# A change to a kernel

A Trainium2 kernel in raw Bass. Each change is traced through the code before it is run; then its result is given, and at the end why.

## The inputs

From the reference program:

~~~python
kernel_name = 'mk_perceiver_d2_seqx_r2_2bd3a8'
~~~

The reference program's inputs, by name, type and shape:

~~~text
x: float32 [4, 128, 512]
ctx_1024: float32 [4, 2048, 512]
mask_BxS2_bk0: bool [4, 2048]
L0_xattn_ln_x_w: float32 [512]
L0_xattn_ln_x_b: float32 [512]
L0_xattn_ln_l_w: float32 [512]
L0_xattn_ln_l_b: float32 [512]
L0_xattn_Wq: float32 [512, 512]
L0_xattn_Wkv: float32 [512, 1024]
L0_xattn_q_scale: float32 [64]
L0_xattn_k_scale: float32 [64]
L0_xattn_Wo: float32 [512, 512]
L0_xattn_ln_o_w: float32 [512]
L0_xattn_ln_o_b: float32 [512]
L0_attn_W_qkv: float32 [512, 1536]
L0_attn_b_qkv: float32 [1536]
L0_attn_W_proj: float32 [512, 512]
L0_attn_b_proj: float32 [512]
L0_attn_qn_w: float32 [32]
L0_attn_kn_w: float32 [32]
L0_ffn_W_r: float32 [512, 512]
L0_ffn_W_k: float32 [512, 512]
L0_ffn_W_v: float32 [512, 512]
L0_ffn_mu_r: float32 [512]
L0_ffn_mu_k: float32 [512]
L1_xattn_wq: float32 [512, 512]
L1_xattn_wk: float32 [512, 512]
L1_xattn_wv: float32 [512, 512]
L1_xattn_wo: float32 [512, 512]
L1_attn_wq: float32 [512, 512]
L1_attn_wk: float32 [512, 512]
L1_attn_wv: float32 [512, 512]
L1_attn_wproj: float32 [512, 512]
L1_attn_g_rms: float32 [32]
L1_ffn_gate_w: float32 [8, 512]
L1_ffn_w1: float32 [8, 512, 2048]
L1_ffn_b1: float32 [8, 2048]
L1_ffn_w2: float32 [8, 2048, 512]
L1_ffn_b2: float32 [8, 512]
~~~

## The kernel

This version passes the check below. Parts that the changes do not touch are left out, as marked.

~~~python
import numpy as np
import concourse.bass as bass
from concourse import mybir
from contextlib import ExitStack
f32 = mybir.dt.float32
f32r = mybir.dt.float32r
bf16 = mybir.dt.bfloat16
u8 = mybir.dt.uint8
i32 = mybir.dt.int32
ALU = mybir.AluOpType
ACT = mybir.ActivationFunctionType
AX = mybir.AxisListType
P = 128
B, N, D = 4, 128, 512
S = 2048
KT = D // P
T = B * N
CT = S // P
LN_EPS = 1e-5
NEG = -1.0e30
GROUPS = D // P
class Cross:
    def __init__(self, layer, heads, latent_keys):
        self.layer, self.H = layer, heads
        self.d = D // heads
        self.hpg = heads // GROUPS
        self.NT = CT + (1 if latent_keys else 0)
        self.keys = self.NT * P
        self.halves = [(0, 1024), (1024, self.keys)]
        self.NQ = -(-self.NT // 4)
        self.nA = (self.NQ + 1) // 2
        self.nD = self.NQ // 2
        self.splits = 4 if layer == 0 else 8
    def quad(self, q):
        return range(4 * q, min(4 * q + 4, self.NT))
HEADS, HD = 16, 32
E, F = 8, 2048
CH = F // 512
FT = F // P
TMAX = T // P + E - 1
X0 = Cross(0, 8, True)
X1 = Cross(1, 16, False)
def tile_steps(eng, nt, body):
    for s in (-2, -1, 0):
        body(s, s)
    with eng.Fori(0, 6) as j:
        for u in (1, 2):
            body(j * 2 + u, u)
    for s in range(13, nt + 1):
        body(s, s)
def head_steps(eng, hpg, body):
    for u in range(hpg):
        body(0, u, u == 0)
    with eng.Fori(1, GROUPS) as g:
        for u in range(hpg):
            body(g, u, False)
def perceiver(nc, a, out):
    top = ExitStack()
    with top:
        def sb(name, shape, dt=f32, ctx=top):
            return ctx.enter_context(nc.sbuf_tensor(name, shape, dt))
        def sem(name):
            return top.enter_context(nc.semaphore(name))
        x_dram = nc.dram_tensor("x_spill", [B, N, D], f32).ap()
        z = sb("z", [P, B, D])
        zT = sb("zT", [P, KT, B, N + 1])
        QT = sb("QT", [P, GROUPS, T])
# ... lines 68 to 74 left out
        ps = top.enter_context(nc.psum_tensor("ps", [P, 8, 512], f32))
        def bank(k, w=512):
            return ps[:, k, 0:w]
# ... lines 78 to 88 left out
        V = sb("V", [P, X0.NT * D], f32, cross)
        SM = sb("SM", [P, 2 * X0.keys], f32, cross)
        PT = sb("PT", [P, 2, 512], f32, cross)
# ... lines 92 to 97 left out
        pmax = sb("pmax", [P, 8], f32, cross)
# ... lines 99 to 116 left out
        def vbuf(k):
            return V[:, k * 2048:(k + 1) * 2048]
# ... lines 119 to 158 left out
        DT = sb("DT", [P, B, P], f32r, moe)
# ... lines 160 to 178 left out
        ex = sb("ex", [P, B, E], f32, moe)
        gate = sb("gate", [P, B], f32, moe)
        pos = sb("pos", [P, B], f32, moe)
        nblk = sb("nblk", [P, E], f32, moe)
# ... lines 183 to 194 left out
            def __init__(self, part):
                self.part = part
            def __missing__(self, name):
                self[name] = sem(f"{self.part}_{name}")
                return self[name]
        xs = {0: Signals("x0"), 1: Signals("x1")}
        xc = Signals("xc")
        tiles, heads_ = B * X0.NT, B * X0.H
        first_adds = dict(x_ld0=B * CT // 2 * 16, x_ld1=B * CT // 2 * 16, t_done=B * CT, zh_ready=tiles, zl_ready=tiles, k_done=tiles, v_done=tiles,
                          kn_ready=tiles, kt_done=tiles, kh_ready=tiles, kl_ready=tiles, v_ready=tiles, qm_ready=heads_, s_done=2 * heads_,
                          s_taken=2 * heads_, nb_ready=heads_, exp_done=heads_, pt_done=heads_ * X0.NQ, ev_a=heads_ * X0.nA, ev_d=heads_ * X0.nD,
                          av_done=heads_ * X0.NQ, ao_done=B)
        def at(X, name, v):
            return xc[name], v + X.layer * first_adds[name]
        outs = sem("outs")
        ln = Signals("ln")
        ms = Signals("self")
        per = dict(qkv_pe=12, qkv_out=12, sq=4, ss=5, nm=1, qk_ready=4, qkt_pe=8, qt_out=4, kt_out=4, qm=4, s_pe=4, s_out=4, e_out=4,
                   pt_pe=16, pt_a=8, pt_d=8, av_pe=4, ao=4, aot_pe=4, aot_a=2, aot_d=2, y_pe=4, x_att=4)
        fs = Signals("ff")
        ws = Signals("selfw")
        es = Signals("moe")
# ... lines 217 to 220 left out
        def _(sp):
            s = xs[0]
            sp.dma_start(x_st, a["x"].rearrange("b n d -> n b d")).then_inc(s["x_in"], 16)
            for dst, src in ((lnw2, a["L0_xattn_ln_l_w"]), (lnb2, a["L0_xattn_ln_l_b"]), (qsc, a["L0_xattn_q_scale"]),
                             (ksc, a["L0_xattn_k_scale"]), (lnw[:, :], a["L0_xattn_ln_x_w"]), (lnb[:, :], a["L0_xattn_ln_x_b"])):
                sp.dma_start(dst, src.rearrange("(o n) -> o n", o=1).partition_broadcast(P)).then_inc(s["x_in"], 16)
            sp.dma_start(wq_st, a["L0_xattn_Wq"].rearrange("(k p) n -> p k n", p=P)).then_inc(s["w_in"], 16)
            sp.dma_start(kvw, a["L0_xattn_Wkv"].rearrange("(k p) n -> p k n", p=P)).then_inc(s["w_in"], 16)
            def context(X, s):
                ctx = a["ctx_1024"].rearrange("b s d -> (b s) d")
                with sp.Fori(0, B) as b:
                    row = sp.snap(b * S)
                    sp.wait_ge(*at(X, "ao_done", b))
                    sp.wait_ge(s["w_split"], X.splits)
                    def load(i, rep):
                        tile = ctx[bass.ds(sp.snap(row + i * P), P), :]
                        if rep >= 2:
                            if X.layer == 0:
                                sp.wait_ge(s["z_norm"], b * CT + i - 1)
                            else:
                                sp.wait_ge(*at(X, "t_done", b * CT + i - 1))
                        sp.dma_start(xin[rep % 2], tile).then_inc(xc[f"x_ld{rep % 2}"], 16)
                    load(0, 0)
                    load(1, 1)
                    with sp.Fori(1, CT // 2) as j:
                        load(j * 2, 2)
                        load(j * 2 + 1, 3)
            def project_in(X, s, wo):
                sp.wait_ge(*at(X, "ao_done", B))
                sp.dma_start(wq_st, wo).then_inc(s["wo_in"], 16)
                if X.layer == 0:
                    sp.dma_start(lnw2, a["L0_xattn_ln_o_w"].rearrange("(o n) -> o n", o=1).partition_broadcast(P)).then_inc(s["wo_in"], 16)
                    sp.dma_start(lnb2, a["L0_xattn_ln_o_b"].rearrange("(o n) -> o n", o=1).partition_broadcast(P)).then_inc(s["wo_in"], 16)
                    sp.dma_start(x_st, a["x"].rearrange("b n d -> n b d")).then_inc(s["wo_in"], 16)
            context(X0, s)
            project_in(X0, s, a["L0_xattn_Wo"].rearrange("(k p) n -> p k n", p=P))
            def row(v):
                return v.rearrange("(o n) -> o n", o=1).partition_broadcast(P)
            def native(w):
                return w.rearrange("(t p) n -> p t n", p=P)
# ... lines 261 to 272 left out
            s = xs[1]
            sp.wait_ge(fs["x_ff"], B)
            sp.dma_start(x_dram.rearrange("b n d -> n b d"), x[:, :, :]).then_inc(spill, 16)
            sp.wait_ge(spill, 16)
            sp.wait_ge(ln["z"], 3 * B)
            sp.dma_start(wq_st, native(a["L1_xattn_wq"])).then_inc(s["w_in"], 16)
            for n, w in enumerate(("L1_xattn_wk", "L1_xattn_wv")):
                sp.dma_start(kv_st[n], native(a[w])).then_inc(s["w_in"], 16)
            context(X1, s)
            sp.wait_ge(*at(X1, "ao_done", B))
            sp.dma_start(wq_st, native(a["L1_xattn_wo"])).then_inc(s["wo_in"], 16)
            sp.dma_start(x_st, x_dram.rearrange("b n d -> n b d")).then_inc(s["wo_in"], 16)
            m = mi[1]
            sp.wait_ge(xs[1]["x_done"], B)
            for n, w in enumerate(("L1_attn_wq", "L1_attn_wk", "L1_attn_wv")):
                sp.dma_start(wst[:, n], native(a[w])).then_inc(ws["w_in"], 16)
            sp.dma_start(wffT[:, 0], native(a["L1_attn_wproj"])).then_inc(ws["w_in"], 16)
            sp.dma_start(gains[:, 0, :], row(a["L1_attn_g_rms"])).then_inc(m["p_in"], 16)
            sp.dma_start(gains[:, 1, :], row(a["L1_attn_g_rms"])).then_inc(m["p_in"], 16)
# ... lines 292 to 296 left out
            blocks = sp.value_load(tab[0:1, TMAX:TMAX + 1], min_val=1, max_val=TMAX)
            w1 = a["L1_ffn_w1"].rearrange("e (k p) f -> e p k f", p=P)
            w2 = a["L1_ffn_w2"].rearrange("e (f p) n -> e p f n", p=P)
            with sp.Fori(0, blocks) as t:
                e = sp.value_load(tab[0:1, bass.ds(t, 1)], min_val=0, max_val=E - 1)
                for c in range(CH):
                    sp.wait_ge(es["ring_free"], t * CH + c + 1)
                    sp.dma_start(w1r[:, c], w1[e, :, :, c * 512:(c + 1) * 512]).then_inc(es[f"w1_in{c}"], 16)
                    sp.dma_start(w2r[:, c], w2[e, :, c * KT:(c + 1) * KT, :]).then_inc(es[f"w2_in{c}"], 16)
                sp.wait_ge(es["y_out"], t)
                sp.dma_start(b2r[:, :], a["L1_ffn_b2"][e, :].rearrange("(o n) -> o n", o=1).partition_broadcast(P)).then_inc(es["b2_in"], 16)
            sp.wait_ge(es["x_moe"], blocks * B)
            sp.dma_start(out.rearrange("b n d -> n b d"), x[:, :, :]).then_inc(outs, 16)
            sp.wait_ge(outs, 16)
        @block.gpsimd
        def _(pool):
            pool.memset(ident[:, :], 0.0).then_inc(s_c, 1)
            pool.memset(rmask[4][:, :], 1.0).then_inc(s_c, 1)
            pool.memset(rmask[2][:, :], 1.0).then_inc(s_c, 1)
            pool.memset(eps[:, :], LN_EPS).then_inc(s_c, 1)
            pool.memset(zT[:, :, :, :], 0.0).then_inc(s_c, 1)
            pool.wait_ge(s_c, 5)
            pool.affine_select(out=ident[:, :], in_=ident[:, :], compare_op=ALU.not_equal, fill=1.0, base=0,
                               pattern=[[-1, P]], channel_multiplier=1).then_inc(s_c, 1)
            n = 6
            for hpg in (4, 2):
                w = P // hpg
                m = rmask[hpg][:, :]
                pool.affine_select(out=m, in_=m, compare_op=ALU.is_ge, fill=0.0, base=0,
                                   pattern=[[-w, hpg]], channel_multiplier=1).then_inc(s_c, 1)
                n += 1
                pool.wait_ge(s_c, n)
                pool.affine_select(out=m, in_=m, compare_op=ALU.is_ge, fill=0.0, base=w - 1,
                                   pattern=[[w, hpg]], channel_multiplier=-1).then_inc(s_c, 1)
                n += 1
            pool.wait_ge(s_c, n)
            s = xs[0]
            with pool.Fori(0, B) as b:
                with pool.Fori(0, CT // 2) as j:
                    for u in (0, 1):
                        i = b * CT + j * 2 + u
                        pool.wait_ge(s["z_norm"], i + 1)
                        pool.tensor_tensor(zt[u], zt[u], lnw[:, :], ALU.mult).then_inc(s["z_ready"], 1)
                        pool.wait_ge(s["z_ready"], i * 2 + 1)
                        pool.tensor_tensor(zt[u], zt[u], lnb[:, :], ALU.add).then_inc(s["z_ready"], 1)
            pool.wait_ge(es["ring_free"], 1)
            pool.memset(ones[:, :], 1.0).then_inc(es["c"], 1)
            pool.memset(upper[:, :], 1.0).then_inc(es["c"], 1)
            pool.iota(slots[:, :], [[1, P]], base=0, channel_multiplier=0, allow_small_or_imprecise_dtypes=True).then_inc(es["c"], 1)
            pool.iota(order[:, :], [[-1, E]], base=E, channel_multiplier=0, allow_small_or_imprecise_dtypes=True).then_inc(es["c"], 1)
            pool.iota(turns[:, :], [[1, TMAX]], base=0, channel_multiplier=0, allow_small_or_imprecise_dtypes=True).then_inc(es["c"], 1)
            pool.wait_ge(es["c"], 5)
            pool.affine_select(out=upper[:, :], in_=upper[:, :], compare_op=ALU.is_gt, fill=0.0, base=0,
                               pattern=[[1, P]], channel_multiplier=-1).then_inc(es["c"], 1)
        @block.scalar
        def _(act):
            def deviation(s, base=0):
                act.wait_ge(s["v"], base + 1)
                act.activation(sd[:, :], mv[:, :, 1], ACT.Sqrt, bias=eps[:, :]).then_inc(s["sd"], 1)
# ... lines 356 to 367 left out
                act.activation(y_st[:, b, :], bank(4 + b), ACT.Square).then_inc(s["q_sq"], 1)
            act.wait_ge(s["q_ss"], 1)
            act.activation(nrm, ssb, ACT.Sqrt).then_inc(s["q_nm"], 1)
            for b in (0, 2):
                act.wait_ge(s["qt_pe"], b + 1)
                act.activation(QT[:, :, b * N:(b + 1) * N], bank(b).rearrange("p (k n) -> p k n", k=KT), ACT.Copy).then_inc(s["qt_ready"], 1)
            def attend(X, s, scale):
                masks = a["mask_BxS2_bk0"].rearrange("b s -> (b s)").bitcast(u8)
                with act.Fori(0, B) as b:
                    act.wait_ge(*at(X, "ao_done", b))
                    if X.layer == 0:
                        act.dma_start(mask8[:, :], masks[bass.ds(b * S, S)].rearrange("(o n) -> o n", o=1).partition_broadcast(P)).then_inc(s["mask_in"], 16)
                    def step(i, rep):
                        t = rep + 1
                        if 0 <= t < X.NT:
                            if t == CT:
                                if rep >= 1:
                                    act.wait_ge(*at(X, "v_done", b * X.NT + i))
                                act.activation(zh[:, t % 2], zT[:, :, b, 1:N + 1], ACT.Copy).then_inc(xc["zh_ready"], 1)
                            else:
                                act.wait_ge(*at(X, "t_done", b * CT + i + 2))
                                if rep >= 1:
                                    act.wait_ge(*at(X, "v_done", b * X.NT + i))
                                act.activation(zh[:, t % 2], bank(t % 2).rearrange("p (k n) -> p k n", k=KT), ACT.Copy).then_inc(xc["zh_ready"], 1)
                        if X.layer == 0 and 0 <= rep + 2 < CT:
                            act.wait_ge(s["st_ready"], b * CT + i + 3)
                            act.activation(xsd[:, rep % 2:rep % 2 + 1], xmv[:, rep % 2, 1:2], ACT.Sqrt, bias=eps[:, :]).then_inc(s["sd_ready"], 1)
                        if 0 <= rep < X.NT:
                            p = rep % 2
                            act.wait_ge(*at(X, "k_done", b * X.NT + i + 1))
                            if X.layer == 0:
                                act.activation(ksq, bank(2 + p), ACT.Square).then_inc(s["sq_ready"], 1)
                                act.wait_ge(s["ss_ready"], b * X.NT + i + 1)
                                act.activation(knm[:, :], kss[:, :], ACT.Sqrt).then_inc(s["nm_ready"], 1)
                            else:
                                if rep >= 2:
                                    act.wait_ge(*at(X, "kt_done", b * X.NT + i - 1))
                                act.activation(kn[p], bank(2 + p), ACT.Copy).then_inc(xc["kn_ready"], 1)
                            act.wait_ge(*at(X, "v_done", b * X.NT + i + 1))
                            act.activation(Vt[:, i, :], bank(4 + p), ACT.Copy).then_inc(xc["v_ready"], 1)
                        if 0 <= rep - 1 < X.NT:
                            p = (rep - 1) % 2
                            act.wait_ge(*at(X, "kt_done", b * X.NT + i))
                            act.activation(KTh[:, :, bass.ts(i - 1, P)], bank(6 + p).rearrange("p (k n) -> p k n", k=KT), ACT.Copy).then_inc(xc["kh_ready"], 1)
                    tile_steps(act, X.NT, step)
                    def copies(hn, u, first):
                        for q in range(0, X.NQ, 2):
                            par = (u * X.NQ + q) % 2
                            w = P * len(X.quad(q))
                            act.wait_ge(*at(X, "pt_done", hn * X.NQ + q + 1))
                            if not (first and q < 2):
                                act.wait_ge(*at(X, "av_done", hn * X.NQ + q - 1))
                            act.activation(PT[:, par, 0:w], bank(5 + par, w), ACT.Copy).then_inc(xc["ev_a"], 1)
                    def head(g, u, first):
                        hn = b * X.H + g * X.hpg + u
                        if not first:
                            copies(hn - 1, (u - 1) % X.hpg, g == 0 and u == 1 if isinstance(g, int) else False)
                        p = u % 2
                        act.wait_ge(*at(X, "nb_ready", hn + 1))
                        act.activation(SMv[:, p, 0:X.keys], SMv[:, p, 0:X.keys], ACT.Exp, scale=scale, bias=nb[:, p:p + 1],
                                       accum_out=rs[:, bass.ds(g * X.hpg + u, 1)]).then_inc(xc["exp_done"], 1)
                    head_steps(act, X.hpg, head)
                    copies(b * X.H + X.H - 1, X.hpg - 1, False)
            attend(X0, s, 8.0)
            def project_out(s):
                for b in (0, 2):
                    act.wait_ge(s["aot_pe"], b + 1)
                    act.activation(zT[:, :, b, 1:N + 1], bank(b).rearrange("p (k n) -> p k n", k=KT), ACT.Copy).then_inc(s["aot_ready"], 1)
            project_out(s)
            deviation(s, 2)
            def layer_norm(u):
                act.wait_ge(ln["v"], u + 1)
                act.activation(sd[:, :], mv[:, :, 1], ACT.Sqrt, bias=eps[:, :]).then_inc(ln["sd"], 1)
                for b in (0, 2):
                    act.wait_ge(ln["zt_pe"], u * B + b + 1)
                    act.activation(zT[:, :, b, 1:N + 1], bank(b).rearrange("p (k n) -> p k n", k=KT), ACT.Copy).then_inc(ln["zt_a"], 1)
            def self_attention(layer):
                def own(name, v):
                    return ms[name], v + layer * per[name]
# ... lines 447 to 514 left out
            with act.Fori(0, blocks) as t:
                e = act.value_load(tab[0:1, bass.ds(t, 1)], min_val=0, max_val=E - 1)
                for c in range(CH):
                    act.wait_ge(es["up"], t * CH + c + 1)
                    for f in range(KT):
                        act.activation(hT[:, c % 2, f, :], ps[:, 2 + c % 2, f * P:(f + 1) * P], ACT.Relu,
                                       bias=b1T[:, bass.ds(e * FT + (c * KT + f), 1)]).then_inc(es["h"], 1)
                act.wait_ge(es["gather"], t + 2)
                act.activation(xeT[:, :, :], bank(0).rearrange("p (k n) -> p k n", k=KT), ACT.Copy).then_inc(es["xe"], 1)
                act.wait_ge(es["y_out"], t + 1)
                act.activation(yh[:, :], ysb[:, :], ACT.Copy).then_inc(es["yh"], 1)
        @block.vector
        def _(dve):
            def normalise(s, src, dst, base):
                for b in range(B):
                    dve.bn_stats(st[:, b, :], src(b))
                dve.drain()
                for b in range(B):
                    i = dve.bn_aggr(mv[:, b, :], st[:, b, :])
                i.then_inc(s["v"], 1)
                dve.wait_ge(s["sd"], base + 1)
                dve.reciprocal(rstd[:, :], sd[:, :])
                dve.drain()
                for b in range(B):
# ... lines 539 to 562 left out
            for b in range(B):
                i = dve.tensor_reduce(ssb[:, b, :], y_st[:, b, :].rearrange("p (h d) -> p h d", h=X0.H), AX.X, ALU.add)
            i.then_inc(s["q_ss"], 1)
            dve.wait_ge(s["q_nm"], 1)
            dve.tensor_scalar(nrm, nrm, 1e-12, None, ALU.max)
            dve.drain()
            dve.reciprocal(ssb, nrm)
            dve.drain()
            for b in range(B):
                q3 = z[:, b, :].rearrange("p (h d) -> p h d", h=X0.H)
                dve.tensor_tensor(q3, bank(4 + b).rearrange("p (h d) -> p h d", h=X0.H),
                                  ssb[:, b, :].unsqueeze(2).to_broadcast([P, X0.H, X0.d]), ALU.mult)
                dve.drain()
                dve.tensor_tensor(q3, q3, qsc.unsqueeze(1).to_broadcast([P, X0.H, X0.d]), ALU.mult).then_inc(s["q_ready"], 1)
            for b in (1, 3):
                dve.wait_ge(s["qt_pe"], b + 1)
                dve.tensor_copy(QT[:, :, b * N:(b + 1) * N], bank(b).rearrange("p (k n) -> p k n", k=KT)).then_inc(s["qt_ready"], 1)
            def attend(X, s, scale):
                with dve.Fori(0, B) as b:
                    if X.layer == 0:
                        dve.wait_ge(s["mask_in"], b * 16 + 16)
                        dve.tensor_scalar(mbias[:, 0:S], mask8[:, :], -1.0, -NEG, ALU.add, ALU.mult)
                        dve.memset(mbias[:, S:X.keys], 0.0)
                    def step(i, rep):
                        if X.layer == 0 and 0 <= rep + 2 < CT:
                            p = rep % 2
                            dve.wait_ge(*at(X, f"x_ld{p}", b * (CT // 2 * 16) + (i - p + 2) * 8 + 16))
                            dve.bn_stats(xst[:, p, :], xin[p])
                            dve.drain()
                            dve.bn_aggr(xmv[:, p, :], xst[:, p, :]).then_inc(s["st_ready"], 1)
                        t = rep + 1
                        if 0 <= t < X.NT:
                            dve.wait_ge(*at(X, "zh_ready", b * X.NT + i + 2))
                            src = zT[:, :, b, 1:N + 1] if t == CT else bank(t % 2).rearrange("p (k n) -> p k n", k=KT)
                            dve.tensor_tensor(zl[:, t % 2], src, zh[:, t % 2].bitcast(f32), ALU.subtract).then_inc(xc["zl_ready"], 1)
                        if X.layer == 0 and 0 <= rep + 2 < CT:
                            dve.wait_ge(s["sd_ready"], b * CT + i + 3)
                            dve.reciprocal(xrs[:, p:p + 1], xsd[:, p:p + 1])
                            dve.drain()
                            if rep >= 0:
                                dve.wait_ge(*at(X, "t_done", b * CT + i + 1))
                            dve.tensor_scalar(zt[p], xin[p], xmv[:, p, 0:1], xrs[:, p:p + 1], ALU.subtract, ALU.mult).then_inc(s["z_norm"], 1)
                        if X.layer == 0 and 0 <= rep < X.NT:
                            p = rep % 2
                            dve.wait_ge(s["sq_ready"], b * X.NT + i + 1)
                            dve.tensor_reduce(kss[:, :], ksq.rearrange("p (h d) -> p h d", h=X.H), AX.X, ALU.add).then_inc(s["ss_ready"], 1)
                            dve.wait_ge(s["nm_ready"], b * X.NT + i + 1)
                            dve.tensor_scalar(knm[:, :], knm[:, :], 1e-12, None, ALU.max)
                            dve.drain()
                            dve.reciprocal(krn[:, :], knm[:, :])
                            dve.drain()
                            if rep >= 2:
                                dve.wait_ge(*at(X, "kt_done", b * X.NT + i - 1))
                            dve.tensor_tensor(kn[p].rearrange("p (h d) -> p h d", h=X.H), bank(2 + p).rearrange("p (h d) -> p h d", h=X.H),
                                              krn[:, :].unsqueeze(2).to_broadcast([P, X.H, X.d]), ALU.mult).then_inc(xc["kn_ready"], 1)
                        if 0 <= rep - 1 < X.NT:
                            p = (rep - 1) % 2
                            dve.wait_ge(*at(X, "kh_ready", b * X.NT + i))
                            dve.tensor_tensor(KTl[:, :, bass.ts(i - 1, P)], bank(6 + p).rearrange("p (k n) -> p k n", k=KT),
                                              KTh[:, :, bass.ts(i - 1, P)].bitcast(f32), ALU.subtract).then_inc(xc["kl_ready"], 1)
                    tile_steps(dve, X.NT, step)
                    def copies(hn, u, first):
                        for q in range(1, X.NQ, 2):
                            par = (u * X.NQ + q) % 2
                            w = P * len(X.quad(q))
                            dve.wait_ge(*at(X, "pt_done", hn * X.NQ + q + 1))
                            if not (first and q < 2):
                                dve.wait_ge(*at(X, "av_done", hn * X.NQ + q - 1))
                            dve.tensor_copy(PT[:, par, 0:w], bank(5 + par, w)).then_inc(xc["ev_d"], 1)
                    def head(g, u, first):
                        hn = b * X.H + g * X.hpg + u
# ... lines 634 to 640 left out
                        dve.drain()
                        dve.scalar_tensor_tensor(Qml[:, p, :], q, row, Qmh[:, p, :].bitcast(f32), ALU.mult, ALU.subtract).then_inc(xc["qm_ready"], 1)
                        for k, (lo, hi) in enumerate(X.halves):
                            dve.wait_ge(*at(X, "s_done", hn * 2 + k + 1))
                            if k == 0 and not (first or second):
                                dve.wait_ge(*at(X, "pt_done", (hn - 1) * X.NQ))
                            src = ps[:, lo // 512:5, :].rearrange("p k n -> p (k n)")[:, 0:hi - lo]
                            m = pmax[:, 2 * p + k:2 * p + k + 1]
                            dve.memset(pmax[:, 4 + 2 * p + k:5 + 2 * p + k], 0.0)
                            if X.layer == 0:
                                dve.tensor_tensor_reduce(out=SMv[:, p, lo:hi], in0=src, in1=mbias[:, lo:hi], scale=1.0, scalar=-3.0e38,
                                                         op0=ALU.add, op1=ALU.max, accum_out=m).then_inc(xc["s_taken"], 1)
                            else:
                                dve.tensor_scalar(SMv[:, p, lo:hi], src, 1.0, None, ALU.mult, ALU.max, accum_out=m).then_inc(xc["s_taken"], 1)
                        dve.drain()
                        dve.tensor_scalar(nb[:, p:p + 1], pmax[:, 2 * p:2 * p + 1], pmax[:, 2 * p + 1:2 * p + 2], -scale, ALU.max, ALU.mult).then_inc(xc["nb_ready"], 1)
                        if not first:
                            copies(hn - 1, (u - 1) % X.hpg, second)
# ... lines 659 to 661 left out
                    dve.drain()
                    dve.wait_ge(*at(X, "av_done", b * (X.H * X.NQ) + X.H * X.NQ))
                    dve.tensor_tensor(z[:, b, :].rearrange("p (h d) -> p h d", h=X.H), bank(7).rearrange("p (h d) -> p h d", h=X.H),
                                      rinv[:, 0:X.H].unsqueeze(2).to_broadcast([P, X.H, X.d]), ALU.mult).then_inc(xc["ao_done"], 1)
            attend(X0, s, 8.0)
            def project_out(s):
                for b in (1, 3):
                    dve.wait_ge(s["aot_pe"], b + 1)
                    dve.tensor_copy(zT[:, :, b, 1:N + 1], bank(b).rearrange("p (k n) -> p k n", k=KT)).then_inc(s["aot_ready"], 1)
# ... lines 671 to 682 left out
            def layer_norm(u):
                dve.drain()
                for b, i in normalise(ln, lambda b: x[:, b, :], lambda b: z[:, b, :], u):
                    i.then_inc(ln["z"], 1)
                for b in (1, 3):
                    dve.wait_ge(ln["zt_pe"], u * B + b + 1)
                    dve.tensor_copy(zT[:, :, b, 1:N + 1], bank(b).rearrange("p (k n) -> p k n", k=KT)).then_inc(ln["zt_d"], 1)
            def heads(t, h):
                return t.rearrange("p (h d) -> p h d", h=h)
            def self_attention(layer, eps_, shift):
                def own(name, v):
                    return ms[name], v + layer * per[name]
# ... lines 695 to 734 left out
                def masked_queries(b):
                    dve.wait_ge(*own("qt_out", b + 1))
                    if b:
                        dve.wait_ge(*own("s_pe", b))
                    for j in range(HEADS // GROUPS):
                        i = dve.tensor_scalar(Qm4[:, :, j, :], QT[:, :, b * N:(b + 1) * N], rmask[4][:, j:j + 1], None, ALU.mult)
                    i.then_inc(ms["qm"], 1)
# ... lines 742 to 832 left out
            def wide(v):
                return v.unsqueeze(2).to_broadcast([P, B, E])
            def over(v):
                return v.unsqueeze(1).to_broadcast([P, B, E])
# ... lines 837 to 840 left out
            dve.drain()
            dve.tensor_tensor(cand[:, :, :], cand[:, :, :], over(order[:, :]), ALU.mult)
            dve.drain()
            dve.tensor_reduce(lm[:, :], cand[:, :, :], AX.X, ALU.max)
            dve.drain()
            dve.tensor_tensor(oh[:, :, :], cand[:, :, :], wide(lm[:, :]), ALU.is_equal).then_inc(es["oh"], 1)
            dve.wait_ge(es["ex_out"], 1)
            dve.tensor_reduce(gate[:, :], ex[:, :, :], AX.X, ALU.add)
            dve.drain()
            dve.reciprocal(gate[:, :], gate[:, :])
            dve.wait_ge(es["ranks"], 1)
            count = ps[:, 6, B * E:(B + 1) * E]
            dve.tensor_scalar(nblk[:, :], count, 0.0, None, ALU.is_gt)
            for j in range(1, T // P):
                dve.drain()
                dve.tensor_scalar(cmp8[:, :], count, float(j * P), None, ALU.is_gt)
                dve.drain()
                dve.tensor_tensor(nblk[:, :], nblk[:, :], cmp8[:, :], ALU.add)
            dve.drain()
# ... lines 860 to 882 left out
            def dispatch():
                for b in range(B):
                    i = dve.tensor_scalar(Dm[:, b, :], slots[:, :], pos[:, b:b + 1], None, ALU.is_equal)
                i.then_inc(es["dm"], 1)
                dve.drain()
                dve.tensor_scalar(pos[:, :], pos[:, :], -float(P), None, ALU.add)
                dve.drain()
            dispatch()
            with dve.Fori(0, blocks) as t:
# ... lines 892 to 895 left out
                dve.wait_ge(es["b2_in"], t * 16 + 16)
                dve.tensor_tensor(ysb[:, :], bank(4), b2r[:, :], ALU.add).then_inc(es["y_out"], 1)
                dve.wait_ge(es["yh"], t + 1)
                dve.tensor_tensor(yl[:, :], ysb[:, :], yh[:, :].bitcast(f32), ALU.subtract).then_inc(es["yl"], 1)
                for b in range(B):
                    dve.wait_ge(es["mixed"], t * B + b + 1)
                    dve.scalar_tensor_tensor(x[:, b, :], bank(5 + b % 3), gate[:, b:b + 1], x[:, b, :], ALU.mult, ALU.add).then_inc(es["x_moe"], 1)
        @block.tensor
        def _(pe):
            def transpose4(dst, src):
                for k in range(KT):
                    i = pe.transpose(dst[:, k * P:(k + 1) * P], src[:, k * P:(k + 1) * P], ident[:, :])
                return i
            def product(dst, lhs, rhs):
                for k in range(KT):
                    i = pe.matmul(dst, lhs(k), rhs(k), start=(k == 0), stop=(k == KT - 1))
                return i
# ... lines 913 to 919 left out
            for b in range(B):
                product(bank(4 + b), lambda k: zT[:, k, b, 1:N + 1], lambda k: wq_st[:, k, :]).then_inc(s["q_pe"], 1)
            for b in range(B):
                pe.wait_ge(s["q_ready"], b + 1)
                transpose4(bank(b), z[:, b, :]).then_inc(s["qt_pe"], 1)
            def attend(X, s):
                pe.wait_ge(s["w_split"], X.splits)
                pe.wait_ge(s["qt_ready"], B)
                with pe.Fori(0, B) as b:
                    pe.wait_ge(*at(X, "ao_done", b))
                    def step(i, rep):
                        t = rep + 1
                        if 0 <= t < CT:
                            if X.layer == 0:
                                pe.wait_ge(s["z_ready"], (b * CT + i + 2) * 2)
                                src = zt[t % 2]
                            else:
                                pe.wait_ge(*at(X, f"x_ld{t % 2}", b * (CT // 2 * 16) + (i + 1 - t % 2) * 8 + 16))
                                src = xin[t % 2]
                            if t >= 2:
                                pe.wait_ge(*at(X, "zl_ready", b * X.NT + i))
                            transpose4(bank(t % 2), src).then_inc(xc["t_done"], 1)
                        if 0 <= rep < X.NT:
                            p = rep % 2
                            n = b * X.NT + i
                            pe.wait_ge(*at(X, "zl_ready", n + 1))
                            if rep >= 2:
                                pe.wait_ge(*at(X, "kn_ready", n - 1))
                            for k in range(KT):
                                pe.matmul(bank(2 + p), zh[:, p, k, :], WKh[:, k, :], start=(k == 0), stop=False)
                                pe.matmul(bank(2 + p), zh[:, p, k, :], WKl[:, k, :], start=False, stop=False)
                                m = pe.matmul(bank(2 + p), zl[:, p, k, :], WKh[:, k, :], start=False, stop=(k == KT - 1))
                            m.then_inc(xc["k_done"], 1)
                            if rep >= 2:
                                pe.wait_ge(*at(X, "v_ready", n - 1))
                            for k in range(KT):
                                pe.matmul(bank(4 + p), zh[:, p, k, :], WVh[:, k, :], start=(k == 0), stop=False)
                                pe.matmul(bank(4 + p), zh[:, p, k, :], WVl[:, k, :], start=False, stop=False)
                                m = pe.matmul(bank(4 + p), zl[:, p, k, :], WVh[:, k, :], start=False, stop=(k == KT - 1))
                            m.then_inc(xc["v_done"], 1)
                        if 0 <= rep - 1 < X.NT:
                            p = (rep - 1) % 2
                            pe.wait_ge(*at(X, "kn_ready", b * X.NT + i))
                            if rep - 1 >= 2:
                                pe.wait_ge(*at(X, "kl_ready", b * X.NT + i - 2))
                            transpose4(bank(6 + p), kn[p]).then_inc(xc["kt_done"], 1)
                    tile_steps(pe, X.NT, step)
                    pe.wait_ge(*at(X, "kl_ready", b * X.NT + X.NT))
                    pe.wait_ge(*at(X, "v_ready", b * X.NT + X.NT))
                    def weigh(g, u, first):
# ... lines 970 to 972 left out
                        def copied(hn, q):
                            if q % 2 == 0:
                                pe.wait_ge(*at(X, "ev_a", hn * X.nA + q // 2 + 1))
                            else:
                                pe.wait_ge(*at(X, "ev_d", hn * X.nD + q // 2 + 1))
                        def turn(q):
                            par = (u * X.NQ + q) % 2
                            if q >= 2:
                                copied(hn, q - 2)
                            elif not first:
                                copied(hn - 1, X.NQ - 2 + q)
                            for n, kt in enumerate(X.quad(q)):
                                i = pe.transpose(ps[:, 5 + par, n * P:(n + 1) * P], SMv[:, u % 2, kt * P:(kt + 1) * P], ident[:, :])
                            i.then_inc(xc["pt_done"], 1)
                        def add(q):
                            par = (u * X.NQ + q) % 2
                            copied(hn, q)
                            for n, kt in enumerate(X.quad(q)):
                                i = pe.matmul(ps[:, 7, bass.ds(h * X.d, X.d)], PT[:, par, n * P:(n + 1) * P], Vt[:, kt, bass.ds(h * X.d, X.d)],
                                              start=(kt == 0), stop=(kt == X.NT - 1))
                            i.then_inc(xc["av_done"], 1)
                        for q in range(X.NQ):
                            turn(q)
                            if q:
                                add(q - 1)
                        add(X.NQ - 1)
                    def head(g, u, first):
                        hn = b * X.H + g * X.hpg + u
                        p = u % 2
                        pe.wait_ge(*at(X, "qm_ready", hn + 1))
                        for k, (lo, hi) in enumerate(X.halves):
                            if not first:
                                pe.wait_ge(*at(X, "s_taken", hn * 2 - 1 + k))
                            for c in range(lo, hi, 512):
# ... lines 1007 to 1010 left out
                                i = pe.matmul(o, Qml[:, p, :], KTh[:, g, c:c + w], start=False, stop=True)
                            i.then_inc(xc["s_done"], 1)
                        if not first:
                            gg, uu = (g, u - 1) if u else (g - 1, X.hpg - 1)
                            weigh(gg, uu, isinstance(g, int) and g == 0 and u == 1)
                    head_steps(pe, X.hpg, head)
                    weigh(GROUPS - 1, X.hpg - 1, False)
            attend(X0, s)
            def project_out(s, wo):
                for b in range(B):
                    pe.wait_ge(*at(X0, "ao_done", B))
                    transpose4(bank(b), z[:, b, :]).then_inc(s["aot_pe"], 1)
                pe.wait_ge(s["aot_ready"], B)
                for b in range(B):
                    product(bank(4 + b), lambda k: zT[:, k, b, 1:N + 1], lambda k: wo[:, k, :]).then_inc(s["y_pe"], 1)
            pe.wait_ge(s["wo_in"], 64)
            project_out(s, wq_st)
            def layer_norm(u):
                for b in range(B):
                    pe.wait_ge(ln["z"], u * B + b + 1)
                    transpose4(bank(b), z[:, b, :]).then_inc(ln["zt_pe"], 1)
                pe.wait_ge(ln["zt_a"], u * 2 + 2)
                pe.wait_ge(ln["zt_d"], u * 2 + 2)
            def tokens(b):
                return lambda k: zT[:, k, b, 1:N + 1]
            def self_attention(layer):
                def own(name, v):
                    return ms[name], v + layer * per[name]
# ... lines 1039 to 1051 left out
                def scores(b):
                    pe.wait_ge(*own("qm", b + 1))
                    if b:
                        pe.wait_ge(*own("s_out", b))
                    for h in range(HEADS):
                        i = pe.matmul(ps[:, h // 4, (h % 4) * N:(h % 4 + 1) * N], Qm[:, h, :], KTm[:, h // 4, b * N:(b + 1) * N], start=True, stop=True)
                    i.then_inc(ms["s_pe"], 1)
                def copied(n):
                    if n % 2 == 0:
                        pe.wait_ge(*own("pt_a", n // 2 + 1))
                    else:
                        pe.wait_ge(*own("pt_d", n // 2 + 1))
# ... lines 1064 to 1115 left out
            def turn_weight(dst, w, k):
                for t in range(KT):
                    i = pe.transpose(dst[:, t * P:(t + 1) * P], w[:, t, k * P:(k + 1) * P], ident[:, :])
                return i
# ... lines 1120 to 1124 left out
                if j >= 8:
                    pe.wait_ge(s["w_hi"], j - 7)
                turn_weight(bank((4 + j) % 8), (wq_st, kv_st[0], kv_st[1])[w], k).then_inc(s["w_tr"], 1)
            pe.wait_ge(s["w_hi"], KT)
            pe.wait_ge(s["w_split"], 4)
            for n in range(KT):
                product(bank(n), lambda k: wqT[:, k, n * P:(n + 1) * P], lambda k: zT[:, k, :, 1:N + 1]).then_inc(s["qt_pe"], 1)
            attend(X1, s)
            for b in range(B):
                pe.wait_ge(*at(X1, "ao_done", B))
                transpose4(bank(b), z[:, b, :]).then_inc(s["aot_pe"], 1)
            pe.wait_ge(s["wo_in"], 32)
            for k in range(KT):
                turn_weight(bank(4 + k), wq_st, k).then_inc(s["wo_tr"], 1)
            pe.wait_ge(s["aot_ready"], B)
            pe.wait_ge(s["wo_a"], 2)
            pe.wait_ge(s["wo_d"], 2)
            for b in range(B):
                product(bank(b), tokens(b), lambda k: wqT[:, k, :]).then_inc(s["y_pe"], 1)
# ... lines 1144 to 1177 left out
            def gather():
                for k in range(KT):
                    o = ps[:, 0, k * P:(k + 1) * P]
                    for b in range(B):
                        pe.matmul(o, zmh[:, b, k * P:(k + 1) * P], Dm[:, b, :], start=(b == 0), stop=False)
                        i = pe.matmul(o, zml[:, b, k * P:(k + 1) * P], Dm[:, b, :], start=False, stop=(b == B - 1))
                i.then_inc(es["gather"], 1)
# ... lines 1185 to 1187 left out
                def up(c):
                    pe.wait_ge(es[f"w1_in{c}"], t * 16 + 16)
                    for f in range(KT):
                        i = product(ps[:, 2 + c % 2, f * P:(f + 1) * P], lambda k: w1r[:, c, k, f * P:(f + 1) * P], lambda k: xeT[:, k, :])
                    i.then_inc(es["up"], 1)
                def down(c):
                    pe.wait_ge(es[f"w2_in{c}"], t * 16 + 16)
                    pe.wait_ge(es["h"], t * FT + (c + 1) * KT)
                    for f in range(KT):
                        i = pe.matmul(bank(4), hT[:, c % 2, f, :], w2r[:, c, f, :], start=(c == 0 and f == 0), stop=(c == CH - 1 and f == KT - 1))
                    i.then_inc(es["ring_free"], 1)
# ... lines 1199 to 1216 left out
def kernel(**inputs):
# ... lines 1218 to 1223 left out
    for name, value in inputs.items():
# ... lines 1225 to 1228 left out
        args[name] = nc.dram_tensor(f"in_{name}", v.shape, _mybir.dt.from_np(v.dtype), kind="ExternalInput").ap()
# ... lines 1230 to 1234 left out
    args["rope"] = nc.dram_tensor("rope_table", table.shape, _mybir.dt.float32, kind="ExternalInput").ap()
    res = nc.dram_tensor("out_x", (B, N, D), _mybir.dt.float32, kind="ExternalOutput").ap()
# ... lines 1237 to 1240 left out
~~~

## The check

Each version is built for the chip and then run in the instruction-level simulator with its race detector on. The run must end, and the outputs must be finite and agree with the reference within bounds. A version can fail by a data race, a semaphore race, a deadlock, NaN or inf, wrong values, a read of memory that it has not written, or a refusal by the build. The simulator fills memory that was never written with NaN and refuses most reads of bytes that still belong to an earlier tile.

## Change 1, to the kernel above

~~~diff
--- before.py
+++ after.py
@@ -203,7 +203,7 @@
         first_adds = dict(x_ld0=B * CT // 2 * 16, x_ld1=B * CT // 2 * 16, t_done=B * CT, zh_ready=tiles, zl_ready=tiles, k_done=tiles, v_done=tiles,
                           kn_ready=tiles, kt_done=tiles, kh_ready=tiles, kl_ready=tiles, v_ready=tiles, qm_ready=heads_, s_done=2 * heads_,
                           s_taken=2 * heads_, nb_ready=heads_, exp_done=heads_, pt_done=heads_ * X0.NQ, ev_a=heads_ * X0.nA, ev_d=heads_ * X0.nD,
-                          av_done=heads_ * X0.NQ, ao_done=B)
+                          av_done=heads_ * X0.NQ, ao_done=B + 1)
         def at(X, name, v):
             return xc[name], v + X.layer * first_adds[name]
         outs = sem("outs")
@@ -230,7 +230,7 @@
                 ctx = a["ctx_1024"].rearrange("b s d -> (b s) d")
                 with sp.Fori(0, B) as b:
                     row = sp.snap(b * S)
-                    sp.wait_ge(*at(X, "ao_done", b))
+                    sp.wait_ge(*at(X, "ao_done", b + 1))
                     sp.wait_ge(s["w_split"], X.splits)
                     def load(i, rep):
                         tile = ctx[bass.ds(sp.snap(row + i * P), P), :]
@@ -246,7 +246,7 @@
                         load(j * 2, 2)
                         load(j * 2 + 1, 3)
             def project_in(X, s, wo):
-                sp.wait_ge(*at(X, "ao_done", B))
+                sp.wait_ge(*at(X, "ao_done", B + 1))
                 sp.dma_start(wq_st, wo).then_inc(s["wo_in"], 16)
                 if X.layer == 0:
                     sp.dma_start(lnw2, a["L0_xattn_ln_o_w"].rearrange("(o n) -> o n", o=1).partition_broadcast(P)).then_inc(s["wo_in"], 16)
@@ -279,7 +279,7 @@
             for n, w in enumerate(("L1_xattn_wk", "L1_xattn_wv")):
                 sp.dma_start(kv_st[n], native(a[w])).then_inc(s["w_in"], 16)
             context(X1, s)
-            sp.wait_ge(*at(X1, "ao_done", B))
+            sp.wait_ge(*at(X1, "ao_done", B + 1))
             sp.dma_start(wq_st, native(a["L1_xattn_wo"])).then_inc(s["wo_in"], 16)
             sp.dma_start(x_st, x_dram.rearrange("b n d -> n b d")).then_inc(s["wo_in"], 16)
             m = mi[1]
@@ -303,7 +303,7 @@
                     sp.wait_ge(es["ring_free"], t * CH + c + 1)
                     sp.dma_start(w1r[:, c], w1[e, :, :, c * 512:(c + 1) * 512]).then_inc(es[f"w1_in{c}"], 16)
                     sp.dma_start(w2r[:, c], w2[e, :, c * KT:(c + 1) * KT, :]).then_inc(es[f"w2_in{c}"], 16)
-                sp.wait_ge(es["y_out"], t)
+                sp.wait_ge(es["y_out"], t + 1)
                 sp.dma_start(b2r[:, :], a["L1_ffn_b2"][e, :].rearrange("(o n) -> o n", o=1).partition_broadcast(P)).then_inc(es["b2_in"], 16)
             sp.wait_ge(es["x_moe"], blocks * B)
             sp.dma_start(out.rearrange("b n d -> n b d"), x[:, :, :]).then_inc(outs, 16)
@@ -374,7 +374,7 @@
             def attend(X, s, scale):
                 masks = a["mask_BxS2_bk0"].rearrange("b s -> (b s)").bitcast(u8)
                 with act.Fori(0, B) as b:
-                    act.wait_ge(*at(X, "ao_done", b))
+                    act.wait_ge(*at(X, "ao_done", b + 1))
                     if X.layer == 0:
                         act.dma_start(mask8[:, :], masks[bass.ds(b * S, S)].rearrange("(o n) -> o n", o=1).partition_broadcast(P)).then_inc(s["mask_in"], 16)
                     def step(i, rep):
@@ -521,7 +521,7 @@
                                        bias=b1T[:, bass.ds(e * FT + (c * KT + f), 1)]).then_inc(es["h"], 1)
                 act.wait_ge(es["gather"], t + 2)
                 act.activation(xeT[:, :, :], bank(0).rearrange("p (k n) -> p k n", k=KT), ACT.Copy).then_inc(es["xe"], 1)
-                act.wait_ge(es["y_out"], t + 1)
+                act.wait_ge(es["y_out"], t + 2)
                 act.activation(yh[:, :], ysb[:, :], ACT.Copy).then_inc(es["yh"], 1)
         @block.vector
         def _(dve):
@@ -578,6 +578,7 @@
                 dve.wait_ge(s["qt_pe"], b + 1)
                 dve.tensor_copy(QT[:, :, b * N:(b + 1) * N], bank(b).rearrange("p (k n) -> p k n", k=KT)).then_inc(s["qt_ready"], 1)
             def attend(X, s, scale):
+                dve.memset(pmax[:, 4:5], 0.0).then_inc(xc["ao_done"], 1)
                 with dve.Fori(0, B) as b:
                     if X.layer == 0:
                         dve.wait_ge(s["mask_in"], b * 16 + 16)
@@ -847,7 +848,7 @@
             dve.wait_ge(es["ex_out"], 1)
             dve.tensor_reduce(gate[:, :], ex[:, :, :], AX.X, ALU.add)
             dve.drain()
-            dve.reciprocal(gate[:, :], gate[:, :])
+            dve.reciprocal(gate[:, :], gate[:, :]).then_inc(es["y_out"], 1)
             dve.wait_ge(es["ranks"], 1)
             count = ps[:, 6, B * E:(B + 1) * E]
             dve.tensor_scalar(nblk[:, :], count, 0.0, None, ALU.is_gt)
@@ -926,7 +927,7 @@
                 pe.wait_ge(s["w_split"], X.splits)
                 pe.wait_ge(s["qt_ready"], B)
                 with pe.Fori(0, B) as b:
-                    pe.wait_ge(*at(X, "ao_done", b))
+                    pe.wait_ge(*at(X, "ao_done", b + 1))
                     def step(i, rep):
                         t = rep + 1
                         if 0 <= t < CT:
@@ -1018,7 +1019,7 @@
             attend(X0, s)
             def project_out(s, wo):
                 for b in range(B):
-                    pe.wait_ge(*at(X0, "ao_done", B))
+                    pe.wait_ge(*at(X0, "ao_done", B + 1))
                     transpose4(bank(b), z[:, b, :]).then_inc(s["aot_pe"], 1)
                 pe.wait_ge(s["aot_ready"], B)
                 for b in range(B):
@@ -1131,7 +1132,7 @@
                 product(bank(n), lambda k: wqT[:, k, n * P:(n + 1) * P], lambda k: zT[:, k, :, 1:N + 1]).then_inc(s["qt_pe"], 1)
             attend(X1, s)
             for b in range(B):
-                pe.wait_ge(*at(X1, "ao_done", B))
+                pe.wait_ge(*at(X1, "ao_done", B + 1))
                 transpose4(bank(b), z[:, b, :]).then_inc(s["aot_pe"], 1)
             pe.wait_ge(s["wo_in"], 32)
             for k in range(KT):
~~~

### Trace

1. The hunks, in order.
- `first_adds`: `ao_done` goes from B=4 to B+1=5. This is the layer-1 offset returned by `at`.
- SP `context`: the wait goes from `b` to `b + 1`.
- SP `project_in`: B becomes B+1.
- SP after `context(X1, s)`: B becomes B+1.
- SP MoE loop: `y_out` goes from `t` to `t + 1`, before the `b2r` load.
- ACT `attend`: `ao_done` `b` becomes `b + 1`, before the `mask8` DMA.
- ACT MoE loop: `y_out` `t + 1` becomes `t + 2`, before `yh` is copied from `ysb`.
- DVE `attend`: new `memset(pmax[:, 4:5])` incrementing `ao_done`.
- DVE: the `gate` reciprocal now increments `y_out`.
- PE `attend`: `b` becomes `b + 1`. PE `project_out` and the layer-1 transposes: B becomes B+1.

2. `ao_done` count in layer 0. Increments: the memset, before the `Fori`, gives 1; the `z[:, b, :]` multiply at the end of each b gives 2, 3, 4, 5. Waits in SP, ACT and PE: b=0 needs 1, b=1 needs 2, b=3 needs 4. At b=1 the value 2 is first reached when the b=0 multiply completes, which is the event the old wait for 1 named. The old b=0 wait for 0 was free; it now needs the memset. `project_in` and `project_out` need 5, the b=3 multiply, as before.

3. `ao_done` count in layer 1. `at(X1, "ao_done", b + 1)` is b + 1 + 5. The value after layer 0 is 5, and the second memset makes it 6. b=0 needs 6, b=1 needs 7 (6 plus one multiply), b=3 needs 9. The final waits need 5 + 5 = 10, and 5 + 1 + 4 = 10 is the total. Had the table stayed at 4, b=1 would have been released by the memset; the line `ao_done=B + 1` rules that out.

4. Can the memset be stuck behind something that now waits for it, in layer 0? DVE reaches `attend` after waits on `q_nm` and `qt_pe` 2 and 4. `qt_pe` comes from PE transposes printed before PE's `attend`, and they need `q_ready` from DVE, also earlier. `q_nm` comes from an ACT Sqrt before ACT's `attend`. The input DMAs `x_in` and `w_in` are issued by SP before `context`. SP already waited for `w_split` before its first load, so that splitting cannot need a load from `context`. The mask DMA is behind ACT's new wait, but its consumer `dve.wait_ge(s["mask_in"], b * 16 + 16)` is inside the loop, after the memset. PE also waits for `qt_ready` B, whose DVE half (b=1,3) sits just before the memset. No cycle forms.

5. The same question in layer 1. SP issues the layer-1 weight DMAs `wq_st` and `kv_st` before `context(X1, s)`. PE's `turn_weight` and query products come before `attend(X1, s)`. Part of the DVE preamble is left out. SP's loads already sat behind `w_split` 8, and PE's attention steps behind `w_split` and `qt_ready`, so the preparation cannot rely on context data. Nothing printed makes the memset depend on a released loop.

6. The new operand. `pmax` is `[P, 8]` f32, and `4:5` is one column over 128 partitions in SBUF, legal for a VectorE memset. Is a live value destroyed? The maxima `m` use columns `2 * p + k`, that is 0 to 3. Column 4 is written by `dve.memset(pmax[:, 4 + 2 * p + k:5 + 2 * p + k], 0.0)` for p=0, k=0. Both writes store 0.0 on the same engine, and no printed line reads the column.

7. Could those bytes still belong to a buffer of the middle phases when the layer-1 memset runs, since `pmax` is in the `cross` context? SP starts layer-1 weights only after `fs["x_ff"]` B and the `x` spill. PE turns those weights after its own earlier work, and the layer-1 QT path uses `qt_pe` from products issued later still. The Trainium skill's TensorE page says matmuls complete in program order, so a wait on such a product covers the earlier PE reads. The exact DVE wait is in a left-out part; the printed chain points to an ordered memset. At layer 0, `pmax` has had no previous user.

8. Does a mixture of increments let an `ao_done` wait be met by the wrong one? All come from DVE: memset, then four multiplies, then memset again. The Trainium skill's PSUM page describes the VectorE queue as strict FIFO, and an engine-attached update fires on completion. Between memset and first multiply there are many waits on other engines and drains. Each threshold therefore has one increment that reaches it.

9. `y_out` count. The reciprocal gives 1; the block t add into `ysb` gives t+2. ACT at t=0 needs 2, at t=1 needs 3, and at the last block needs blocks+1, always the add for that block. SP at t=0 needs 1, the reciprocal; at t=1 it needs 2, the block 0 add that reads `b2r`. Overwriting `b2r` thus remains behind its reader.

10. Can SP's t=0 wait block? SP reads `blocks` from `tab`, and DVE computes `nblk` after the reciprocal. The reciprocal needs `ex_out` and a drained `gate`, neither fed by `b2r`. The wait is satisfiable before the first block. At t=0 DVE waits for `b2_in` 16, and SP supplies it without needing the add of block 0.

11. Is there another reader of either semaphore whose threshold was not shifted? Left-out PE lines in the MoE loop could wait on `y_out`; their content is not printed. The printed order limits the need: `yl` is computed after `yh` and the `ysb` add, and DVE's `mixed` waits consume PE products for the same block before the next `ysb` add. `bank(4)` is next started by `down(0)` of the following block; the PE wait in front of mixing is among the missing lines. No printed waiter was left behind for `y_out`, and each printed `ao_done` waiter is shifted.

12. Attaching an increment to the reciprocal alters no data: `gate` is next read by `scalar_tensor_tensor` inside the block loop, past several drains and waits. No semaphore is added, since both names already exist.

13. Weighing. Both semaphores gain one initial credit from DVE and every printed threshold rises by one, with the layer-1 base raised to match. Riskiest is the layer-1 `memset(pmax[:, 4:5])`, which runs earlier than the attention's other `pmax` writes; the `x_ff` wait ahead of the layer-1 weight loads, then the PE products and the DVE preamble, stand before it. The thresholds themselves close at `ao_done=B + 1` and `act.wait_ge(es["y_out"], t + 2)`. The forecast is that the version passes, with the remaining doubt in unprinted waiters.

Verdict before the run: it passes the check (chance of passing: 91 in 100).

### Result

The version passed the check.

## Why change 1 passed

A near version deadlocked:

~~~text
DeadlockException: Deadlock detected!
simulate(): machine quiescent with 20 timeline(s) still parked — deadlock:
  Core 0: DVE waits for SP, SP waits for DVE.
  The program has branches, so an instruction said to be still to come may never run.
  Core 0: DVE is stuck at I-3122 (TensorTensor, kernel.py:898): moe_b2_in (Sem136) is 0 and must
~~~

From that version to this one:

~~~diff
--- before.py
+++ after.py
@@ -849,5 +849,5 @@
             dve.tensor_reduce(gate[:, :], ex[:, :, :], AX.X, ALU.add)
             dve.drain()
-            dve.reciprocal(gate[:, :], gate[:, :])
+            dve.reciprocal(gate[:, :], gate[:, :]).then_inc(es["y_out"], 1)
             dve.wait_ge(es["ranks"], 1)
             count = ps[:, 6, B * E:(B + 1) * E]
~~~

The rule, from the code: a counter whose thresholds all rise by one needs exactly one extra increment (one per layer where a per-layer base rises too), and that increment must not depend on a raised wait which needs it. The place most easily broken is `y_out`. SP now runs `sp.wait_ge(es["y_out"], t + 1)` before the `b2r` load, so block 0 needs 1. DVE's only in-loop increment, the add into `ysb`, first waits for `b2_in` at `t * 16 + 16`, which that load supplies. The line that breaks the circle is `dve.reciprocal(gate[:, :], gate[:, :]).then_inc(es["y_out"], 1)`, reached before the block loop.

The near version lacks only that `then_inc`. Its message matches: "DVE waits for SP, SP waits for DVE", with DVE stuck at the TensorTensor because `moe_b2_in` is 0. SP is likely parked on the `y_out` wait at t=0; the printed part of the message does not name SP's instruction.

With the increment, block 0's add brings the count to 2, which ACT's `t + 2` needs, and SP's t=1 wait for 2 still follows the add that read `b2r`.

`ao_done` works alike, with one extra increment per layer: in layer 0 the memset gives 1 and four multiplies give 5. The layer-1 base of 5 matches, and the second memset gives 6, so layer 1 runs from 6 to 10.

The trace in hindsight. The forecast was right. Steps 9 and 10 decided it: "The reciprocal gives 1", and SP's t=0 wait is met before the first block. Steps 2 and 3 recount correctly: 1 to 5, then 6 to 10. Step 13 names the layer-1 memset as riskiest, while the near version failed at the `y_out` credit; step 10 had already closed that place. Steps 4, 5, 7 and 11 leaned partly on left-out lines (layer preparation, the DVE wait before layer 1, PE waits in the block loop). The pass settles those doubts for the simulator's run only; it settles nothing about the chip.

To carry over. When every wait on a semaphore is raised by one, find the added increment (one per layer where a per-layer base rises too), check that it comes before any instruction that depends on a raised wait which needs it, and recount the first trip, the last trip and any per-layer base.
